# A change to a kernel

A Trainium2 kernel in Tile. Each change is traced through the code before it is run; then its result is given, and at the end why.

## The inputs

The reference program's inputs, by name, type and shape:

~~~text
L0_attn_X: float32 [4, 512, 512]
L0_attn_ln_w: float32 [512]
L0_attn_ln_b: float32 [512]
L0_attn_W_in: float32 [512, 1536]
L0_attn_W_out: float32 [512, 512]
L0_ffn_gate_w: float32 [512, 64]
L0_ffn_bias: float32 [64]
L0_ffn_w_gate: float32 [64, 512, 192]
L0_ffn_w_up: float32 [64, 512, 192]
L0_ffn_w_down: float32 [64, 192, 512]
L0_ffn_ws_gate: float32 [512, 192]
L0_ffn_ws_up: float32 [512, 192]
L0_ffn_ws_down: float32 [192, 512]
~~~

## The kernel

This version passes the check below. Parts that the changes do not touch are left out, as marked.

~~~python
import math
from contextlib import ExitStack
import concourse.bass as bass
import concourse.tile as tile
from concourse import mybir
from concourse.masks import make_identity
from concourse._compat import with_exitstack
F32 = mybir.dt.float32
BF = mybir.dt.bfloat16
U32 = mybir.dt.uint32
I32 = mybir.dt.int32
AF = mybir.ActivationFunctionType
ALU = mybir.AluOpType
AX = mybir.AxisListType
P = 128
B, S, D = 4, 512, 512
T = B * S
NT = T // P
TPB = S // P
DC = D // P
H, DH = 16, 32
HG = P // DH
NC = H // HG
ROT = DH // 2
E, K, F = 64, 6, 192
G, KG = 8, 4
EG = E // G
# ... lines 28 to 30 left out
EPS = 1e-5
SA, SB = 12, 8
XW = D + E
WS, WX = 2, 3
FC = F - P
GA = 6
# ... lines 37 to 43 stand in the diff
        if self.left:
            self.left.pop(0)[1]()
    def short(self):
        if self.left and self.left[0][0] < 1.0:
            self.take()
    def long(self, keep=0):
# ... lines 50 to 58 stand in the diff
    nc = tc.nc
    X = X.flatten_outer_dims()
    out = out.flatten_outer_dims()
    const = ctx.enter_context(tc.tile_pool(name="const", bufs=1))
    small = ctx.enter_context(tc.tile_pool(name="small", bufs=4))
    xp = ctx.enter_context(tc.tile_pool(name="xp", bufs=3))
    wp = ctx.enter_context(tc.tile_pool(name="wp", bufs=WS))
    dram = ctx.enter_context(tc.tile_pool(name="dram", bufs=1, space=bass.MemoryType.DRAM))
    gw = const.tile([P, DC, E], F32, name="gw")
    nc.scalar.dma_start(gw, gate_w.rearrange("(p c) e -> p c e", c=DC))
    bias_h = const.tile([P, E], F32, name="bias_h")
    nc.scalar.dma_start(bias_h, bias.partition_broadcast(P))
    nc.gpsimd.tensor_scalar(bias_h, bias_h, 0.5, None, ALU.add)
    wsgu = const.tile([P, 2, DC, F], F32, name="wsgu")
    wsd = const.tile([FH, 2, D], F32, name="wsd")
    lnw_b = const.tile([P, D], F32, name="lnw_b")
    lnb_b = const.tile([P, D], F32, name="lnb_b")
# ... lines 76 to 80 left out
    before = const.tile([P, P], BF, name="before")
    nc.gpsimd.affine_select(out=before, in_=ones, compare_op=ALU.is_gt, fill=0.0, base=0,
                            pattern=[[1, P]], channel_multiplier=-1)
    ones8 = const.tile([P, G, G], F32, name="ones8")
    nc.gpsimd.memset(ones8, 1.0)
    lower = const.tile([P, G, G], F32, name="lower")
    nc.gpsimd.affine_select(out=lower, in_=ones8, compare_op=ALU.is_gt, fill=0.0, base=0,
                            pattern=[[1, G], [-1, G]], channel_multiplier=0)
    digit_a = const.tile([P, SA, EG], BF, name="digit_a")
    nc.gpsimd.iota(digit_a, pattern=[[1, SA], [0, EG]], base=1, channel_multiplier=0,
                   allow_small_or_imprecise_dtypes=True)
    digit_b = const.tile([P, SB, EG], BF, name="digit_b")
    nc.gpsimd.iota(digit_b, pattern=[[1, SB], [0, EG]], base=0, channel_multiplier=0,
                   allow_small_or_imprecise_dtypes=True)
    part_1 = const.tile([P, 1], F32, name="part_1")
    nc.gpsimd.iota(part_1, pattern=[[0, 1]], base=1, channel_multiplier=1, allow_small_or_imprecise_dtypes=True)
    dump = const.tile([P, 1], F32, name="dump")
# ... lines 98 to 104 stand in the diff
                                pattern=[[-1, EG], [-EG, SA]], channel_multiplier=1)
        nc.vector.tensor_reduce(same, eyes, AX.X, ALU.max)
        band = once.tile([CAP, SA], BF, name="band")
        nc.vector.tensor_reduce(band, eyes.rearrange("p e a -> p a e"), AX.X, ALU.max)
        nc.gpsimd.memset(sel, 0.0)
        for b in range(SB):
# ... lines 111 to 141 stand in the diff
            nc.tensor.matmul(gu[:rows, :2 * F].rearrange("p (w f) -> p w f", w=2),
                             lhsT=bT[:, c, :], rhs=weights[:, :, c, :], start=c == 0, stop=c == DC - 1)
        sg = pool.tile([P, F], F32, tag="sg", name="sg")
        h = pool.tile([P, F], F32, tag="h", name="h")
        nc.scalar.activation(sg[:rows], gu[:rows, 0:F], AF.Tanh, scale=0.5)
        nc.vector.scalar_tensor_tensor(sg[:rows], sg[:rows], 1.0, gu[:rows, 0:F], ALU.add, ALU.mult)
        nc.vector.tensor_mul(h[:rows], sg[:rows], gu[:rows, F:2 * F])
        return h
    xn_d = [dram.tile([T + P, XW], F32, tag=f"xn_d{i}", name=f"xn_d{i}") for i in range(2)]
    total = [[dram.tile([T + P, D], F32, tag=f"total{i}{j}", name=f"total{i}{j}") if (i, j) != (1, 0) else out
              for j in range(2)] for i in range(2)]
    late_d = dram.tile([S, D], F32, tag="late_d", name="late_d")
    def clear(layer, tiles):
        done = [nc.sync.dma_start(total[layer][1][t * P:(t + 1) * P, :], zero[:, :D]).ins for t in tiles]
        if NT in tiles:
# ... lines 157 to 162 left out
    SENT = mybir.DependencyInfo(mybir.DependencyClass.Sync, mybir.DependencyReason.DATA)
    loaded = {}
    def load_pair(layer, n, extra):
# ... lines 166 to 171 left out
        return [lambda: nc.sync.dma_start(wg, w_gate[two].rearrange("t (p c) f -> p t c f", c=DC)),
                lambda: nc.sync.dma_start(wu, w_up[two].rearrange("t (p c) f -> p t c f", c=DC)),
                lambda: nc.sync.dma_start(wd, w_down[two].rearrange("t f d -> (t f) d").rearrange("(k p) d -> p k d", p=P))]
    def load_now(*args):
        for go in load_pair(*args):
            go()
    class Route:
        def __init__(self, layer):
            self.layer = layer
            self.before_g = const.tile([P, E], BF, tag=f"before{layer}", name="before_g")
            nc.vector.memset(self.before_g, 0.0)
            self.acc = const.tile([CAP, G, 2 * SB, EG], BF, tag="acc", name="acc")
            self.en = const.tile([CAP, E], U32, tag="en", name="en")
            self.stats, self.xn, self.xT, self.lgs, self.h, self.hT = {}, {}, {}, {}, {}, {}
            self.M, self.Ms, self.late = {}, {}, []
        def use(self, rp, psT, psM, xn_bufs, xt_bufs, span):
# ... lines 188 to 195 stand in the diff
            if g not in self.lgs:
                self.lgs[g] = self.rp.tile([P, TPB, E], F32, tag="lgs", name="lgs")
        def row(self, g, xs, i):
            t = g * TPB + i
            xn = self.rp.tile([P, D], F32, tag="xn", name="xn", bufs=self.xn_bufs)
            rs, off = self.stats.pop((g, i))
            nc.scalar.activation(xn.rearrange("p (c q) -> p q c", c=DC), xs[i].rearrange("p (q c) -> p q c", c=DC),
                                 AF.Identity, scale=rs, bias=off)
            nc.sync.dma_start(xn_d[self.layer][t * P:(t + 1) * P, 0:D], xn)
            self.xn[g, i] = xn
        def turn(self, g, i):
            xT = self.xp.tile([P, DC, P], F32, tag="xT", name="xT", bufs=self.xt_bufs)
            transposed(xT, self.xn.pop((g, i)), DC, P, P, self.psT, nc.scalar.copy)
            self.xT[g, i] = xT
        def score(self, g, i):
            lg = self.psM.tile([P, 512], F32, tag="ps", name="lg")
            for c in range(DC):
                nc.tensor.matmul(lg[:, :E], lhsT=self.xT[g, i][:, c, :], rhs=gw[:, c, :],
# ... lines 214 to 219 stand in the diff
                                           ALU.mult, ALU.add)
            gs = sb.rearrange("p t (g e) -> p (t g) e", g=G)
            m1 = rp.tile([P, TPB * G, 4], F32, tag="m1", name="m1", bufs=1)
            m2 = rp.tile([P, TPB * G, 4], F32, tag="m2", name="m2", bufs=1)
            mt = rp.tile([P, TPB * G, 2], F32, tag="mt", name="mt", bufs=1)
            nc.vector.tensor_tensor(m1, gs[:, :, 0:4], gs[:, :, 4:8], ALU.max)
            nc.vector.tensor_tensor(m2, gs[:, :, 0:4], gs[:, :, 4:8], ALU.min)
            for w in (2, 1):
                nc.vector.tensor_tensor(mt[:, :, 0:w], m1[:, :, 0:w], m1[:, :, w:2 * w], ALU.min)
# ... lines 229 to 234 stand in the diff
            own = grp.unsqueeze(3).to_broadcast([P, TPB, G, G])
            gt = rp.tile([P, TPB, G, G], F32, tag="gt", name="gt", bufs=1)
            eq = rp.tile([P, TPB, G, G], F32, tag="eq", name="eq", bufs=1)
            nc.vector.tensor_tensor(gt, other, own, ALU.is_gt)
            nc.vector.tensor_tensor(eq, other, own, ALU.is_equal)
            eqv = eq.rearrange("p t g j -> p t (g j)")
# ... lines 241 to 246 stand in the diff
            inn = rp.tile([P, TPB * G], F32, tag="inn", name="inn")
            off = rp.tile([P, TPB * G], F32, tag="off", name="off")
# ... lines 249 to 254 stand in the diff
            nc.vector.tensor_tensor(sx[:, :, :E].rearrange("p t (g e) -> p t g e", g=G),
# ... lines 256 to 261 stand in the diff
            nc.vector.memset(top[:, :, K:], BIG)
# ... lines 263 to 268 stand in the diff
            nc.vector.tensor_copy(Ms[:, 0, :], self.before_g)
            for i in range(1, TPB):
                nc.vector.tensor_add(Ms[:, i, :], Ms[:, i - 1, :], M[:, i - 1, :])
# ... lines 272 to 277 stand in the diff
            nc.vector.tensor_reduce(den, wt, AX.X, ALU.add)
            nc.vector.reciprocal(den, den)
            nc.vector.tensor_scalar(den, den, W_SCALE, None, ALU.mult)
            nc.vector.tensor_tensor(wt, wt, den.unsqueeze(2).to_broadcast([P, TPB, E]), ALU.mult)
            self.late.append((xn_d[self.layer][g * S:(g + 1) * S, D:XW].rearrange("(t p) e -> p t e", p=P), wt))
        def count(self, g):
            rp, M, Ms = self.rp, self.M.pop(g), self.Ms.pop(g)
            pp = self.psM.tile([P, 512], F32, tag="ps", name="pp")
            n = TPB * E
            nc.tensor.matmul(pp[:, :n], lhsT=before, rhs=M.rearrange("p t e -> p (t e)"), start=True, stop=False)
            nc.tensor.matmul(pp[:, :n], lhsT=ones, rhs=Ms.rearrange("p t e -> p (t e)"), start=False, stop=True)
            ppv = pp[:, :n].rearrange("p (t e) -> p t e", t=TPB)
            q = rp.tile([P, TPB, E], I32, tag="eq", name="q", bufs=1)
            nc.vector.tensor_copy(q, ppv)
            nc.vector.tensor_single_scalar(q, q, SB.bit_length() - 1, ALU.arith_shift_right)
            lo = rp.tile([P, TPB, E], BF, tag="lo", name="lo", bufs=1)
            nc.vector.scalar_tensor_tensor(lo, q, -float(SB), ppv, ALU.mult, ALU.add)
            nc.vector.scalar_tensor_tensor(M, ppv, float(CAP), M, ALU.is_lt, ALU.mult)
            hv = rp.tile([P, TPB, E], BF, tag="hv", name="hv", bufs=1)
            nc.vector.scalar_tensor_tensor(hv, q, 1.0, M, ALU.add, ALU.mult)
            self.hv, self.lo = hv, lo
        def digits(self, g, i):
            rp, n = self.rp, self.span
            hi, lo = [t[:, i:i + n, :].rearrange("p t (g e) -> p (t g) e", g=G) for t in (self.hv, self.lo)]
# ... lines 302 to 319 stand in the diff
                for q in range(h):
                    for j in range(n):
                        r = j * G + k * h + q
                        nc.tensor.matmul(ov[:, q].rearrange("p w e -> p (w e)"),
                                         lhsT=A[:, r].rearrange("p a e -> p (a e)"),
                                         rhs=V[:, r].rearrange("p w b -> p (w b)"), start=j == 0, stop=j == n - 1)
                to = self.acc[:, k * h:(k + 1) * h]
                if g + i == 0:
                    nc.vector.tensor_copy(to, ov)
                else:
                    nc.vector.tensor_tensor(to, ov, to, ALU.add)
        def finish(self):
            Z = self.rp.tile([CAP, 2, SB, G, EG], BF, tag="Z", name="Z", bufs=1)
# ... lines 333 to 351 left out
        def down(self, g, xs, i, to=None):
# ... lines 353 to 359 left out
        def store(self):
# ... lines 361 to 363 left out
    def experts(layer, en, extra, psA, psB, psD):
        with ExitStack() as s:
            ep = s.enter_context(tc.tile_pool(name=f"ep{layer}", bufs=2))
            rows = {}
# ... lines 368 to 374 left out
            def turn(e):
                bTs[e] = ep.tile([P, DC, CAP], F32, tag="bT", name="bT", bufs=4)
                transposed(bTs[e], rows[e], DC, P, CAP, psA, nc.vector.tensor_copy)
            def hidden(n):
                wg, wu, _ = loaded[layer, n]
# ... lines 380 to 420 left out
            turn(0)
            turn(1)
            for n in range(E // 2 + 1):
                for e in range(2 * n + GA, min(2 * n + GA + 2, E)):
                    load_rows(e)
                if n + 1 < E // 2:
                    turn(2 * n + 2)
                    turn(2 * n + 3)
                if n < E // 2:
                    hidden(n)
                if n > 0:
                    down(n - 1)
# ... lines 433 to 444 stand in the diff
            xs = []
            for t in range(NT):
                g, i = divmod(t, TPB)
                x = (rp if g == 0 else xp).tile([P, D], F32, tag=f"x{i}", name=f"x{i}", bufs=1 if g == 0 else 3)
                nc.sync.dma_start(x, X[t * P:(t + 1) * P, :])
                if i == 0:
                    xs.append([])
                xs[g].append(x)
                if t == TPB - 1:
                    nc.sync.dma_start(wsgu[:, 0], ws_gate.rearrange("(p c) f -> p c f", c=DC))
# ... lines 455 to 461 stand in the diff
                    route.row(0, xs[0], i)
                    route.turn(0, i)
                if i > 0:
                    route.score(0, i - 1)
            rest = [go for n in range(WS + WX) for go in load_pair(0, n, extra)]
            more = [lambda t=t: clear(0, (t,)) for t in range(NT + 1)]
            more += [lambda: nc.sync.dma_start(rope_sb, rope.rearrange("(i p) c -> p i c", p=P)),
                     lambda: nc.sync.dma_start(lnw_b, ln_w.partition_broadcast(P)),
                     lambda: nc.sync.dma_start(lnb_b, ln_b.partition_broadcast(P))]
            def some(n):
                for todo in (rest, more):
                    for _ in range(min(n, len(todo))):
                        todo.pop(0)()
            for g in range(B):
# ... lines 476 to 482 left out
                for i in range(TPB + 1):
                    if i > 0 and g < B - 1:
                        route.turn_h(g, i - 1)
                    if i < TPB and g < B - 1:
                        route.turn(g + 1, i)
                        route.gate(g, i)
                        route.score(g + 1, i)
                        if i + 1 < TPB:
                            route.row(g + 1, xs[g + 1], i + 1)
                    route.store()
                    some(1)
                    if i == TPB - 1:
                        route.count(g)
                    if i > 0 and g < B - 1:
# ... lines 497 to 509 stand in the diff
                if i > 0:
                    route.turn_h(B - 1, i - 1)
                    route.down(B - 1, xs[B - 1], i - 1, late_d[(i - 1) * P:i * P, :])
            route.store()
    win = []
    for n in range(4):
        if n % 2 == 0:
            slot = wp.tile([P, 4608], F32, tag="w", name="w")
        win.append(slot[:, n % 2 * DC * D:(n % 2 + 1) * DC * D].rearrange("p (c f) -> p c f", c=DC))
        src = W_out if n == 3 else W_in[:, n * D:(n + 1) * D]
        nc.sync.dma_start(win[n], src.rearrange("(c p) f -> p c f", p=P))
    with ExitStack() as s:
        qp = s.enter_context(tc.tile_pool(name="qp", bufs=2))
        ap = s.enter_context(tc.tile_pool(name="ap", bufs=2))
# ... lines 524 to 584 stand in the diff
                    nc.tensor.matmul(pq, lhsT=lTs[i][:, c, :], rhs=win[n][:, c, :],
                                     start=c == 0, stop=c == DC - 1)
                if n == 2:
                    nc.scalar.copy(v[b][:, i, :], pq)
                    return
                qk = ap.tile([P, H, DH], F32, tag="qk", name="qk")
# ... lines 591 to 596 stand in the diff
                    nc.vector.tensor_tensor(
                        rt[:, :, o:ROT:2], qk[:, :, 1 - o:ROT:2],
                        sinb[:, o:ROT:2].unsqueeze(1).to_broadcast([P, H, ROT // 2]), ALU.mult)
                nc.vector.tensor_tensor(qk[:, :, 0:ROT], qk[:, :, 0:ROT], cosb, ALU.mult)
                nc.vector.tensor_add(qk[:, :, 0:ROT], qk[:, :, 0:ROT], rt)
            def heads(i, n):
                to = (qT, kT)[n][b][:, :, i * P:(i + 1) * P]
                if n == 0:
# ... lines 605 to 615 stand in the diff
                if i + 1 < TPB:
                    pieces.append((0.5, lambda i=i: turn(i + 1)))
                pieces.append((3.4, lambda i=i: proj(i, 2)))
# ... lines 619 to 651 stand in the diff
                    pieces.append((0.3, lambda i=i: route.turn_h(b, i - 1)))
                pieces.append((4.3, lambda i=i: gated(i)))
                if i + 1 < TPB:
# ... lines 655 to 678 stand in the diff
            for c in range(NC):
                for q in range(TPB):
                    scs = [psS.tile([P, 2, S], F32, tag="sc", name="sc") for _ in range(2)]
                    for j in range(HG):
                        rows = slice(j * DH, (j + 1) * DH)
                        nc.tensor.matmul(scs[j // 2][:, j % 2, :], lhsT=qT[b][rows, c, q * P:(q + 1) * P],
                                         rhs=kT[b][rows, c, :], start=True, stop=True)
# ... lines 686 to 691 stand in the diff
                                             bias=nmq[:, q, j * DH + c:j * DH + c + 1],
                                             accum_out=sm[:, q, j, c:c + 1])
                    pieces.long(keep)
            nc.scalar.activation(sm, sm, AF.Ln)
            nc.vector.tensor_tensor(nmv[:, :, :, 0:NC], nmv[:, :, :, 0:NC], sm, ALU.subtract)
        def rows_of_sums(b):
            nmT[b] = qp.tile([P, S], F32, tag="nmT", name="nmT", bufs=1)
            ps = psT.tile([P, 512], F32, tag="ps", name="ps_m")
            for q in range(TPB):
                nc.tensor.transpose(ps[:, q * P:(q + 1) * P], nmq[:, q, :], ident)
            nc.scalar.copy(nmT[b], ps)
        def context(b, pieces, room):
            cx = {}
            def scores(c, kt):
                scs = [psS.tile([P, 2, S], F32, tag="sc", name="sct") for _ in range(2)]
                for j in range(HG):
                    rows = slice(j * DH, (j + 1) * DH)
                    nc.tensor.matmul(scs[j // 2][:, j % 2, :], lhsT=kT[b][rows, c, kt * P:(kt + 1) * P],
                                     rhs=qT[b][rows, c, :], start=True, stop=False)
                for j in range(HG):
                    rows = slice(j * DH, j * DH + NC)
# ... lines 713 to 720 left out
            def values(c, kt, pTs):
                if kt == 0:
                    if room:
                        cx[c] = psT.tile([P, 512], F32, tag="ps", name="cx")
                    elif c % 2 == 0:
                        both = psS.tile([P, 2, S], F32, tag="sc", name="cx")
                        cx[c], cx[c + 1] = both[:, 0, :], both[:, 1, :]
                for j in range(HG):
                    h = c * HG + j
                    nc.tensor.matmul(cx[c][j * DH:(j + 1) * DH, :], lhsT=v[b][:, kt, h * DH:(h + 1) * DH],
                                     rhs=pTs[j // 2][:, j % 2, :], start=kt == 0, stop=kt == TPB - 1)
                if kt == TPB - 1:
                    nc.vector.tensor_copy(qT[b][:, c, :], cx.pop(c))
            held = None
            for c in range(NC):
                for kt in range(TPB):
                    scs = scores(c, kt)
                    pieces.short()
                    pTs = exps(scs)
# ... lines 740 to 789 stand in the diff
                work.take()
                work.take()
            if b + 2 == B:
# ... lines 793 to 803 stand in the diff
            p[1]()
        load_now(1, 1, None)
    with ExitStack() as s:
        extra = s.enter_context(tc.tile_pool(name="wx1", bufs=WX))
        for n in range(WS, WS + WX):
            load_now(1, n, extra)
        psA = s.enter_context(tc.tile_pool(name="psA1", bufs=2, space=bass.MemoryType.PSUM))
        psB = s.enter_context(tc.tile_pool(name="psB1", bufs=2, space=bass.MemoryType.PSUM))
        psD = s.enter_context(tc.tile_pool(name="psD1", bufs=4, space=bass.MemoryType.PSUM))
        with ExitStack() as f:
            g = B - 1
            route.use(f.enter_context(tc.tile_pool(name="rp2", bufs=1)), psA, psD, TPB, TPB, TPB)
            for tiles in ((0, 1), (2, 3)):
                route.begin(g, xs[g], tiles)
                for i in tiles:
                    route.row(g, xs[g], i)
            for i in range(TPB + 1):
                if i < TPB:
                    route.turn(g, i)
                if i > 0:
                    route.score(g, i - 1)
            route.choose(g)
            for i in range(TPB):
                route.gate(g, i)
                route.turn_h(g, i)
                if i > 0:
# ... lines 830 to 835 stand in the diff
            route.store()
        experts(1, route.en, extra, psA, psB, psD)
        for t in range(NT):
            rows = slice(t * P, (t + 1) * P)
            nc.gpsimd.dma_start(out[rows, :], total[1][1][rows, :], accum_op=ALU.add, max_dma_last_dim=D)
# ... lines 841 to 843 left out
def _rope_table():
    import numpy as np
    f = np.float32
    inv = f(1.0) / np.power(f(10000.0), np.arange(0, ROT, 2, dtype=f) / f(ROT)).astype(f)
    ang = np.arange(S, dtype=f)[:, None] * inv[None, :]
# ... lines 849 to 851 left out
def kernel(**inputs):
# ... lines 853 to 861 left out
    for name, a in given.items():
        arrays[f"in_{name}_dram"] = a
        args.append(nc.dram_tensor(f"in_{name}_dram", a.shape, _mybir.dt.from_np(a.dtype), kind="ExternalInput").ap())
    args.append(nc.dram_tensor("out_0_dram", (B, S, D), _mybir.dt.float32, kind="ExternalOutput").ap())
# ... lines 866 to 869 left out
~~~

## The check

Each version is built for the chip and then run in the instruction-level simulator with its race detector on. The run must end, and the outputs must be finite and agree with the reference within bounds. A version can fail by a data race, a semaphore race, a deadlock, NaN or inf, wrong values, a read of memory that it has not written, or a refusal by the build. The simulator fills memory that was never written with NaN and refuses most reads of bytes that still belong to an earlier tile. Tile gives a tile its slot at its first write; tiles of one tag take their slots in the order in which the code first writes them, while other ready work may be reordered; a deadlock over slots is found when the kernel is built. The race detector takes semaphore waits and drains, with what follows from them, as order. Queue order serves between TensorE's matmuls and transposes, except in the row-tile case below; on another engine it does not order a compute instruction's write after an earlier compute instruction's read, whatever the distance. It also counts as data races, when nothing orders them, two engines on one PSUM bank and 32-partition quadrant, reads included; two matmuls from different row tiles of one tiling mode into one bank and quadrant; and two Pool instructions in which different Q7 cores both read or both write the same 16 partitions, the cores being counted from each operand's start partition. A wait on an engine's compute instruction covers its earlier compute instructions. Most reads of SBUF or PSUM bytes last written under another tensor's name are refused, padding included.

## Change 1, to the kernel above

~~~diff
--- before.py
+++ after.py
@@ -37,7 +37,7 @@
 W_SCALE = 0.25 * 2.5
 class Pieces:
     def __init__(self):
-        self.left = []
+        self.left, self.deferred, self.later = [], [], []
     def add(self, pieces):
         self.left.extend(pieces)
     def take(self):
@@ -50,9 +50,16 @@
         if sum(p[0] >= 1.0 for p in self.left) > keep:
             self.short()
             self.take()
+    def flush(self, n=0):
+        todo, self.deferred = self.deferred + self.later[:n], []
+        del self.later[:n]
+        for go in todo:
+            go()
     def all(self):
         while self.left:
             self.take()
+            self.flush()
+        self.flush(len(self.later))
 @with_exitstack
 def macaron_kernel(ctx: ExitStack, tc: tile.TileContext, X, ln_w, ln_b, W_in, W_out, gate_w, bias,
                    w_gate, w_up, w_down, ws_gate, ws_up, ws_down, rope, out):
@@ -98,7 +105,15 @@
     nc.gpsimd.iota(dump, pattern=[[0, 1]], base=T + 1, channel_multiplier=1, allow_small_or_imprecise_dtypes=True)
     same = const.tile([CAP, EG], BF, name="same")
     sel = const.tile([CAP, SB, SA, SB], BF, name="sel")
+    pick = const.tile([P, NC, P], F32, name="pick")
     with tc.tile_pool(name="once", bufs=1) as once:
+        pick1 = once.tile([P, NC, P], F32, name="pick1")
+        nc.gpsimd.memset(pick1, 1.0)
+        nc.gpsimd.memset(pick, 0.0)
+        for j in range(HG):
+            nc.gpsimd.affine_select(out=pick[j * DH:j * DH + DH], in_=pick1[j * DH:j * DH + DH],
+                                    compare_op=ALU.is_equal, fill=0.0, base=0,
+                                    pattern=[[-1, NC], [0, P]], channel_multiplier=1)
         eyes = once.tile([CAP, EG, SA], BF, name="eyes")
         nc.gpsimd.affine_select(out=eyes, in_=ones[:CAP, :EG * SA].rearrange("p (e a) -> p e a", e=EG),
                                 compare_op=ALU.is_equal, fill=0.0, base=0,
@@ -111,31 +126,38 @@
             nc.gpsimd.tensor_copy(sel[:, b, :, b], band)
     zero = const.tile([P, XW], F32, name="zero")
     nc.gpsimd.memset(zero, 0.0)
-    def norm_stats(rows, own=""):
-        n = len(rows)
-        def stat(name, *dims, dtype=F32):
-            return small.tile([P, n, *dims], dtype, tag=name + own, name=name)
-        st, mv, v, c, rs = stat("st", 6), stat("mv", 2), stat("v"), stat("c"), stat("rs")
-        half = stat("half", dtype=I32)
+    def row_stats(rows, own=""):
+        mv = small.tile([P, len(rows), 2], F32, tag="mv" + own, name="mv")
         for i, r in enumerate(rows):
-            nc.vector.bn_stats(st[:, i, :], r)
-            nc.vector.bn_aggr(mv[:, i, :], st[:, i, :])
-        nc.vector.tensor_scalar(v, mv[:, :, 1], EPS, None, ALU.add)
+            st = small.tile([P, 6], F32, tag="st", name="st")
+            nc.vector.bn_stats(st, r)
+            nc.vector.bn_aggr(mv[:, i, :], st)
+        return mv
+    def rsqrt(v, n):
+        c, rs = (small.tile([P, n], F32, tag=f"{t}{n}", name=t) for t in ("c", "rs"))
+        half = small.tile([P, n], I32, tag=f"half{n}", name="half")
         nc.vector.tensor_single_scalar(half, v.bitcast(I32), 1, ALU.arith_shift_right)
         nc.vector.tensor_scalar(rs.bitcast(I32), half, -1.0, float(0x5f3759df), ALU.mult, ALU.add)
         for _ in range(3):
             nc.vector.scalar_tensor_tensor(c, rs, -0.5, rs, ALU.mult, ALU.mult)
             nc.vector.tensor_mul(c, c, v)
             nc.vector.scalar_tensor_tensor(rs, c, 1.5, rs, ALU.add, ALU.mult)
-        return mv, rs
-    def normalize(dst, src, mv, rs, i):
-        nc.vector.tensor_scalar(dst, src, mv[:, i, 0:1], rs[:, i:i + 1], ALU.subtract, ALU.mult)
+        return rs
+    def norm_stats(mv, n):
+        v = small.tile([P, n], F32, tag=f"v{n}", name="v")
+        nc.vector.tensor_scalar(v, mv[:, :, 1], EPS, None, ALU.add)
+        return rsqrt(v, n)
+    def both_stats(mv, n):
+        v = small.tile([P, 2, n], F32, tag=f"vv{n}", name="vv")
+        nc.vector.tensor_scalar(v[:, 0], mv[:, :, 1], EPS, None, ALU.add)
+        nc.vector.tensor_scalar(v[:, 1], mv[:, :, 1], 1.0 + EPS, EPS * EPS, ALU.mult, ALU.add)
+        return rsqrt(v.rearrange("p w n -> p (w n)"), 2 * n)
     def transposed(dst, src, n, w, rows, pool, copy):
         ps = pool.tile([P, 512], F32, tag="ps", name="ps_t")
         view = ps[:w, :n * rows].rearrange("p (c r) -> p c r", c=n)
         for c in range(n):
             nc.tensor.transpose(view[:, c, :], src[:, c * w:(c + 1) * w], ident[:rows, :rows])
-        copy(dst, view)
+        return copy(dst, view)
     def gate_up(bT, weights, rows, psum, pool):
         gu = psum.tile([P, 512], F32, tag="ps", name="gu")
         for c in range(DC):
@@ -188,8 +210,11 @@
             self.rp, self.psT, self.psM, self.span = rp, psT, psM, span
             self.xn_bufs, self.xt_bufs, self.xp = xn_bufs, xt_bufs, rp
         def begin(self, g, xs, tiles=range(TPB)):
-            mv, rs = norm_stats([xs[i] for i in tiles], "r")
-            off = small.tile([P, len(tiles)], F32, tag="off", name="off")
+            self.ready(g, row_stats([xs[i] for i in tiles], "r"), tiles)
+        def ready(self, g, mv, tiles=range(TPB)):
+            n = len(tiles)
+            rs = norm_stats(mv, n)
+            off = small.tile([P, n], F32, tag="off", name="off")
             self.begun = nc.vector.scalar_tensor_tensor(off, mv[:, :, 0], -1.0, rs, ALU.mult, ALU.mult).ins
             for k, i in enumerate(tiles):
                 self.stats[g, i] = rs[:, k:k + 1], off[:, k:k + 1]
@@ -214,6 +239,9 @@
                                  start=c == 0, stop=c == DC - 1)
             nc.scalar.activation(self.lgs[g][:, i, :], lg[:, :E], AF.Tanh, scale=0.5)
         def choose(self, g):
+            for _ in self.choices(g):
+                pass
+        def choices(self, g):
             rp, tanhs = self.rp, self.lgs[g]
             sb = rp.tile([P, TPB, E], F32, tag="sb", name="sb", bufs=1)
             nc.vector.scalar_tensor_tensor(sb, tanhs, 0.5, bias_h.unsqueeze(1).to_broadcast([P, TPB, E]),
@@ -229,6 +257,7 @@
                 nc.vector.tensor_tensor(m1[:, :, 0:w], m1[:, :, 0:w], m1[:, :, w:2 * w], ALU.max)
                 nc.vector.tensor_tensor(m2[:, :, 0:w], m2[:, :, 0:w], m2[:, :, w:2 * w], ALU.max)
                 nc.vector.tensor_tensor(m2[:, :, 0:w], m2[:, :, 0:w], mt[:, :, 0:w], ALU.max)
+            yield
             grp = rp.tile([P, TPB, G], F32, tag="grp", name="grp")
             nc.vector.tensor_add(grp.rearrange("p t g -> p (t g)"), m1[:, :, 0], m2[:, :, 0])
             other = grp.unsqueeze(2).to_broadcast([P, TPB, G, G])
@@ -241,6 +270,7 @@
             nc.vector.tensor_tensor(
                 eqv, eqv, lower.rearrange("p g j -> p (g j)").unsqueeze(1).to_broadcast([P, TPB, G * G]),
                 ALU.mult)
+            yield
             nc.vector.tensor_add(gt, gt, eq)
             rank = rp.tile([P, TPB, G], F32, tag="rank", name="rank")
             nc.vector.tensor_reduce(rank, gt, AX.X, ALU.add)
@@ -249,6 +279,7 @@
             rankf = rank.rearrange("p t g -> p (t g)")
             nc.vector.tensor_scalar(inn, rankf, float(KG), None, ALU.is_lt)
             nc.vector.tensor_scalar(off, rankf, float(KG), NEG, ALU.is_ge, ALU.mult)
+            yield
             nc.vector.tensor_tensor(gs, gs, inn.unsqueeze(2).to_broadcast([P, TPB * G, EG]), ALU.mult)
             sx = rp.tile([P, TPB, E + 8 - K], F32, tag="gt", name="sx", bufs=1)
             nc.vector.memset(sx[:, :, E:], BIG)
@@ -256,6 +287,7 @@
                                     sb.rearrange("p t (g e) -> p t g e", g=G),
                                     off.rearrange("p (t g) -> p t g", t=TPB).unsqueeze(3).to_broadcast([P, TPB, G, EG]),
                                     ALU.add)
+            yield
             top = rp.tile([P, TPB, 8], F32, tag="top", name="top")
             for i in range(TPB):
                 nc.vector.max(top[:, i, :], sx[:, i, :E])
@@ -263,6 +295,7 @@
             sy = rp.tile([P, TPB, E + 8 - K], F32, tag="eq", name="sy", bufs=1)
             for i in range(TPB):
                 nc.vector.match_replace(sy[:, i, :], top[:, i, :], sx[:, i, :], 0.5 * BIG)
+            yield
             M = rp.tile([P, TPB, E], BF, tag="M", name="M", bufs=2)
             nc.vector.tensor_tensor(M, sx[:, :, :E], sy[:, :, :E], ALU.not_equal)
             Ms = rp.tile([P, TPB, E], BF, tag="Ms", name="Ms", bufs=2)
@@ -272,6 +305,7 @@
             if g < NT // TPB - 1:
                 nc.vector.tensor_add(self.before_g, Ms[:, TPB - 1, :], M[:, TPB - 1, :])
             self.M[g], self.Ms[g] = M, Ms
+            yield
             wt = rp.tile([P, TPB, E], F32, tag="sb", name="wt", bufs=1)
             nc.vector.scalar_tensor_tensor(wt, tanhs, 1.0, M, ALU.add, ALU.mult)
             den = rp.tile([P, TPB], F32, tag="den", name="den")
@@ -302,18 +336,21 @@
             A = rp.tile([P, n * G, SA, EG], BF, tag="A", name="A", bufs=1)
             nc.vector.tensor_tensor(A, hi.unsqueeze(2).to_broadcast([P, n * G, SA, EG]),
                                     digit_a.unsqueeze(1).to_broadcast([P, n * G, SA, EG]), ALU.is_equal)
-            L = rp.tile([P, n * G, SB, EG], BF, tag="L", name="L", bufs=1)
+            self.L = L = rp.tile([P, n * G, SB, EG], BF, tag="L", name="L", bufs=1)
             nc.vector.tensor_tensor(L, lo.unsqueeze(2).to_broadcast([P, n * G, SB, EG]),
                                     digit_b.unsqueeze(1).to_broadcast([P, n * G, SB, EG]), ALU.is_equal)
-            V = rp.tile([P, n * G, 2, SB * EG], BF, tag="V", name="V", bufs=1)
-            Lf = L.rearrange("p t b e -> p t (b e)")
+            self.A = A
+        def tokens(self, g, i):
+            n = self.span
+            V = self.rp.tile([P, n * G, 2, SB * EG], BF, tag="V", name="V", bufs=1)
+            Lf = self.L.rearrange("p t b e -> p t (b e)")
             nc.scalar.activation(V[:, :, 0, :], Lf, AF.Copy, scale=part_1)
             for j in range(n):
                 r = slice(j * G, (j + 1) * G)
                 nc.scalar.activation(V[:, r, 1, :], Lf[:, r, :], AF.Copy, scale=float(g * TPB + i + j))
-            self.AV = A, V
+            self.V = V
         def spread(self, g, i):
-            (A, V), n, h = self.AV, self.span, G // 2
+            A, V, n, h = self.A, self.V, self.span, G // 2
             for k in range(2):
                 o = self.psM.tile([P, 512], F32, tag="ps", name="o")
                 ov = o[:CAP].rearrange("p (g w e) -> p g w e", g=h, e=EG)
@@ -433,12 +470,21 @@
                     if n + WS + WX - 1 < E // 2:
                         load_now(layer, n + WS + WX - 1, extra)
     ctx.enter_context(tc.manual_schedule(engines={mybir.EngineType.PE}))
+    xas = {}
+    def load(b, i):
+        x = xp.tile([P, D], F32, tag=f"x{i}", name=f"x{i}")
+        rows = slice((b * TPB + i) * P, (b * TPB + i + 1) * P)
+        nc.sync.dma_start(x, total[0][0][rows, :])
+        for more in (total[0][1][rows, :], late_d[i * P:(i + 1) * P, :])[:1 + (b == B - 1)]:
+            nc.gpsimd.dma_start(x, more, accum_op=ALU.add, max_dma_last_dim=D)
+        xas.setdefault(b, []).append(x)
     with ExitStack() as s:
         extra = s.enter_context(tc.tile_pool(name="wx0", bufs=WX))
         psA = s.enter_context(tc.tile_pool(name="psA", bufs=2, space=bass.MemoryType.PSUM))
         psB = s.enter_context(tc.tile_pool(name="psB", bufs=2, space=bass.MemoryType.PSUM))
         psD = s.enter_context(tc.tile_pool(name="psD", bufs=4, space=bass.MemoryType.PSUM))
         late = s.enter_context(tc.tile_pool(name="late", bufs=1))
+        late2 = s.enter_context(tc.tile_pool(name="late2", bufs=1))
         with ExitStack() as f:
             rp = f.enter_context(tc.tile_pool(name="rp0", bufs=2))
             f.enter_context(tc.manual_schedule(engines={mybir.EngineType.SP}))
@@ -455,7 +501,7 @@
                     nc.sync.dma_start(wsgu[:, 1], ws_up.rearrange("(p c) f -> p c f", c=DC))
                     nc.sync.dma_start(wsd, ws_down.rearrange("(c p) d -> p c d", p=FH))
             route = Route(0)
-            route.use(rp, psA, psD, 2, 2 * TPB, 2)
+            route.use(rp, psA, psD, 2, TPB + 1, 2)
             route.begin(0, xs[0])
             for i in range(TPB + 1):
                 if i < TPB:
@@ -497,13 +543,17 @@
                         route.down(g, xs[g], i - 1)
                 for i in range(0, TPB, route.span):
                     route.digits(g, i)
+                    route.tokens(g, i)
                     route.spread(g, i)
             route.finish()
             route.store()
             some(len(more))
         experts(0, route.en, extra, psA, psB, psD)
         with ExitStack() as f:
-            route.use(f.enter_context(tc.tile_pool(name="rp3", bufs=TPB)), psA, psD, 1, 1, 1)
+            f.enter_context(tc.manual_schedule(engines={mybir.EngineType.SP}))
+            route.use(late2, psA, psD, 1, 1, 1)
+            for i in range(TPB):
+                load(0, i)
             for i in range(TPB + 1):
                 if i < TPB:
                     route.gate(B - 1, i)
@@ -524,61 +574,48 @@
         rp = s.enter_context(tc.tile_pool(name="rp1", bufs=1))
         psS = s.enter_context(tc.tile_pool(name="psS", bufs=3, space=bass.MemoryType.PSUM))
         psT = s.enter_context(tc.tile_pool(name="psT", bufs=2, space=bass.MemoryType.PSUM))
-        s.enter_context(tc.manual_schedule(engines={mybir.EngineType.Activation}))
+        s.enter_context(tc.manual_schedule(engines={mybir.EngineType.Activation, mybir.EngineType.DVE}))
         route = Route(1)
         route.use(rp, psT, psT, 1, 3, 2)
-        pick1 = ap.tile([P, NC, P], F32, tag="qk", name="pick1")
-        nc.gpsimd.memset(pick1, 1.0)
-        pick = qp.tile([P, NC, P], F32, name="pick", bufs=1)
-        nc.gpsimd.memset(pick, 0.0)
-        for j in range(HG):
-            nc.gpsimd.affine_select(out=pick[j * DH:j * DH + DH], in_=pick1[j * DH:j * DH + DH],
-                                    compare_op=ALU.is_equal, fill=0.0, base=0,
-                                    pattern=[[-1, NC], [0, P]], channel_multiplier=1)
         nmq = qp.tile([P, TPB, P], F32, name="nmq", bufs=1)
-        nc.gpsimd.memset(nmq, 0.0)
+        nc.vector.memset(nmq, 0.0)
         nmv = nmq.rearrange("p q (j r) -> p q j r", j=HG)
-        xs, stats, qT, kT, v, nmT, rowed = {}, {}, {}, {}, {}, {}, {}
-        def collect(b, i):
-            x = xp.tile([P, D], F32, tag=f"x{i}", name=f"x{i}")
-            rows = slice((b * TPB + i) * P, (b * TPB + i + 1) * P)
-            nc.sync.dma_start(x, total[0][0][rows, :])
-            for more in (total[0][1][rows, :], late_d[i * P:(i + 1) * P, :])[:1 + (b == B - 1)]:
-                odd = ap.tile([P, D], F32, tag="odd", name="odd")
-                nc.sync.dma_start(odd, more)
-                nc.vector.tensor_add(x, x, odd)
-            xs.setdefault(b, []).append(x)
+        xs, stats, qT, kT, v, nmT, keyed = xas, {}, {}, {}, {}, {}, {}
+        work = Pieces()
         def places(b):
             qT[b] = qp.tile([P, DC, S], F32, tag="qT", name="qT")
             kT[b] = qp.tile([P, DC, S], F32, tag="kT", name="kT")
             v[b] = qp.tile([P, TPB, D], F32, tag="v", name="v")
-        def first(b, tiles):
-            mv, rs = norm_stats([xs[b][i] for i in tiles], "f")
-            off, up = (small.tile([P, len(tiles)], F32, tag=t, name=t) for t in ("foff", "up"))
-            nc.vector.scalar_tensor_tensor(off, mv[:, :, 0], -1.0, rs, ALU.mult, ALU.mult)
-            nc.vector.tensor_scalar(up, rs, 1.0, None, ALU.add)
+        def first(b, mv, tiles):
+            n = len(tiles)
+            rs = both_stats(mv, n)
+            off, up = (small.tile([P, n], F32, tag=f"{t}{n}", name=t) for t in ("foff", "up"))
+            nc.vector.scalar_tensor_tensor(off, mv[:, :, 0], -1.0, rs[:, 0:n], ALU.mult, ALU.mult)
+            nc.vector.tensor_scalar(up, rs[:, 0:n], 1.0, None, ALU.add)
             for k, i in enumerate(tiles):
-                stats[b, i] = [t[:, k:k + 1] for t in (rs, off, up)]
-        def norm(b, i):
-            rs, off, up = stats[b, i]
-            nc.scalar.activation(v[b][:, i, :], xs[b][i], AF.Identity, scale=rs, bias=off)
-            nc.scalar.activation(xs[b][i], xs[b][i], AF.Identity, scale=up, bias=off)
-        def second(b, tiles):
-            mv, rs = norm_stats([v[b][:, i, :] for i in tiles], "s")
-            for k, i in enumerate(tiles):
-                stats[b, i] = mv[:, k:k + 1], rs[:, k:k + 1]
-        def qkv(b, lead=True):
-            ls, lns, lTs, qks = [v[b][:, i, :] for i in range(TPB)], {}, {}, {}
+                stats[b, i] = mv[:, k, 0:1], rs[:, n + k:n + k + 1], off[:, k:k + 1], up[:, k:k + 1]
+        def summed(b):
+            held = []
+            for tiles in ((0, 1), (2, 3)):
+                work.later.append(lambda tiles=tiles: held.append(row_stats([xs[b][i] for i in tiles], "f")))
+            for k, tiles in enumerate(((0, 1), (2, 3))):
+                work.later.append(lambda k=k, tiles=tiles: first(b, held[k], tiles))
+        def qkv(b):
+            lns, lTs, qks = {}, {}, {}
             def row(i):
-                l, (mv, rs) = ls[i], stats[b, i]
+                if b == 0:
+                    first(b, row_stats(xs[b][i:i + 1], "f"), (i,))
+                while (b, i) not in stats:
+                    work.flush(1)
+                m, rr, _, _ = stats[b, i]
                 lns[i] = ap.tile([P, D], F32, tag="row", name="ln")
-                nc.vector.scalar_tensor_tensor(lns[i], l, mv[:, 0, 0:1], lnw_b, ALU.subtract, ALU.mult)
-                return nc.vector.scalar_tensor_tensor(lns[i], lns[i], rs[:, 0:1], lnb_b, ALU.mult, ALU.add).ins
+                nc.vector.scalar_tensor_tensor(lns[i], xs[b][i], m, lnw_b, ALU.subtract, ALU.mult)
+                nc.vector.scalar_tensor_tensor(lns[i], lns[i], rr, lnb_b, ALU.mult, ALU.add)
             def turn(i):
                 lTs[i] = ap.tile([P, DC, P], F32, tag="lT", name="lT")
                 transposed(lTs[i], lns.pop(i), DC, P, P, psT, nc.scalar.copy)
             def proj(i, n):
-                if n == 0 and lead and i + 1 < TPB:
+                if n == 0 and i + 1 < TPB:
                     row(i + 1)
                 pq = psT.tile([P, 512], F32, tag="ps", name="pq")
                 for c in range(DC):
@@ -591,6 +628,8 @@
                 rt = ap.tile([P, H, ROT], F32, tag="rt", name="rt")
                 qks[i, n] = qk.rearrange("p h d -> p (h d)")
                 nc.scalar.copy(qks[i, n], pq)
+                work.deferred.append(lambda: turned(i, qk, rt))
+            def turned(i, qk, rt):
                 cosb = rope_sb[:, i, 0:ROT].unsqueeze(1).to_broadcast([P, H, ROT])
                 sinb = rope_sb[:, i, ROT:2 * ROT]
                 for o in range(2):
@@ -605,11 +644,10 @@
                     transposed(to, qks.pop((i, n)), DC, P, P, psT, lambda d, f: nc.scalar.activation(
                         d, f, AF.Copy, scale=1.0 / math.sqrt(DH)))
                 else:
-                    transposed(to, qks.pop((i, n)), DC, P, P, psT, nc.scalar.copy)
-            if not lead:
-                rowed[b] = row
-            pieces = [(0.1, lambda: row(0))] if lead else []
-            pieces.append((0.5, lambda: turn(0)))
+                    keyed[b] = transposed(to, qks.pop((i, n)), DC, P, P, psT, nc.scalar.copy).ins
+                    _, _, off, up = stats[b, i]
+                    nc.scalar.activation(xs[b][i], xs[b][i], AF.Identity, scale=up, bias=off)
+            pieces = [(0.1, lambda: row(0)), (0.5, lambda: turn(0))]
             for i in range(TPB):
                 pieces.append((3.4, lambda i=i: proj(i, 0)))
                 pieces.append((3.4, lambda i=i: proj(i, 1)))
@@ -619,33 +657,40 @@
                 pieces.append((0.5, lambda i=i: heads(i, 0)))
                 pieces.append((0.5, lambda i=i: heads(i, 1)))
             return pieces
-        def project(b, then=None):
+        def project(b):
             def part(q):
                 po = psT.tile([P, 512], F32, tag="ps", name="po")
                 for c in range(NC):
                     nc.tensor.matmul(po, lhsT=qT[b][:, c, q * P:(q + 1) * P], rhs=win[3][:, c, :],
                                      start=c == 0, stop=c == NC - 1)
                 nc.vector.tensor_add(xs[b][q], xs[b][q], po)
-                if then is not None:
-                    norm(then, q)
-                    if q % 2:
-                        second(then, (q - 1, q))
             return [(3.4, lambda q=q: part(q)) for q in range(TPB)]
+        def begun(b):
+            held = []
+            for tiles in ((0, 1), (2, 3)):
+                work.later.append(lambda tiles=tiles: held.append(row_stats([xs[b][i] for i in tiles], "r")))
+            for k, tiles in enumerate(((0, 1), (2, 3))):
+                work.later.append(lambda k=k, tiles=tiles: route.ready(b, held[k], tiles))
         def behind(b, then=None):
             def scored(i):
                 route.score(b, i)
                 if i + 1 < TPB:
                     route.row(b, xs[b], i + 1)
                 else:
-                    route.choose(b)
+                    steps = route.choices(b)
+                    work.later[:0] = [lambda: next(steps, None)] * 7 + [route.store]
             def gated(i):
                 route.store()
                 if i > 0:
                     route.down(b, xs[b], i - 1)
                 route.gate(b, i)
                 if i > 1 and then is not None:
-                    collect(then, i - 2)
-            pieces = [(0.5, lambda: route.turn(b, 0))]
+                    load(then, i - 2)
+            def first_row():
+                while (b, 0) not in route.stats:
+                    work.flush(1)
+                route.row(b, xs[b], 0)
+            pieces = [(0.1, first_row), (0.5, lambda: route.turn(b, 0))]
             for i in range(TPB):
                 pieces.append((1.4, lambda i=i: scored(i)))
                 if i > 0:
@@ -655,24 +700,26 @@
                     pieces.append((0.5, lambda i=i: route.turn(b, i + 1)))
             def last():
                 route.down(b, xs[b], TPB - 1)
+                while b not in route.M:
+                    work.flush(1)
                 route.store()
                 route.count(b)
+                if then is not None:
+                    load(then, 2)
+                    load(then, 3)
             def spread(i):
                 if i > 0:
                     route.spread(b, i - route.span)
                 if i < TPB:
                     route.digits(b, i)
-                if then is not None:
-                    if i == 0:
-                        collect(then, 2)
-                        collect(then, 3)
-                        first(then, (0, 1))
-                    elif i == 2:
-                        first(then, (2, 3))
+                if i == 0 and then is not None:
+                    summed(then)
             pieces.append((0.3, lambda: route.turn_h(b, TPB - 1)))
             pieces.append((1.7, last))
             for i in range(0, TPB + 1, route.span):
                 pieces.append((0.6, lambda i=i: spread(i)))
+                if i < TPB:
+                    pieces.append((1.0, lambda i=i: route.tokens(b, i)))
             return pieces
         def sums(b, pieces, keep):
             sm = qp.tile([P, TPB, HG, NC], F32, tag="sm", name="sm")
@@ -686,6 +733,7 @@
                     for pair in range(2):
                         nc.vector.tensor_reduce(nmv[:, q, 2 * pair:2 * pair + 2, c], scs[pair], AX.X, ALU.max,
                                                 negate=True)
+                    pieces.flush(2)
                     pieces.short()
                     for j in range(HG):
                         nc.scalar.activation(scs[j // 2][:, j % 2, :], scs[j // 2][:, j % 2, :], AF.Exp,
@@ -740,50 +788,34 @@
                     if held is not None:
                         values(*held)
                     pieces.long()
+                    pieces.flush(2)
                     held = (c, kt, pTs)
             values(*held)
-        work = Pieces()
         places(0)
-        work.add(qkv(0, False))
-        last = None
+        work.add(qkv(0))
         for i in range(TPB):
-            with ExitStack() as f:
-                if last is not None:
-                    f.enter_context(tc.issue_after(last))
-                collect(0, i)
-                first(0, (i,))
-                norm(0, i)
-                second(0, (i,))
-                last = rowed[0](i)
-        for i in range(TPB):
-            with tc.issue_after(last):
-                collect(1, i)
-        work.all()
-        with tc.issue_after(last):
-            first(1, range(TPB))
-            places(1)
-            for i in range(TPB):
-                norm(1, i)
-            second(1, range(TPB))
-        mark = small.tile([P, 1], F32, tag="mark", name="mark")
-        started = nc.vector.tensor_copy(mark, kT[0][:, DC - 1, S - 1:S]).ins
+            load(1, i)
+        while work.left:
+            work.take()
+            work.flush()
+        summed(1)
+        places(1)
         for ins in clear(1, range(NT + 1)):
-            tc.add_manual_dep(ins, started.name, SENT, reason="behind the loads of the sums")
+            tc.add_manual_dep(ins, keyed[0].name, SENT, reason="behind the loads of the sums")
         rest = (1.0, lambda: None)
         for b in range(B):
             if b > 0:
                 if b + 1 < B:
                     places(b + 1)
-                work.add(project(b - 1, b + 1 if b + 1 < B else None))
+                work.add(project(b - 1))
+                work.add([(0.1, lambda b=b: begun(b - 1))])
             if b + 1 < B:
                 work.add(qkv(b + 1))
             if b == B - 1:
-                work.add([rest, (1.0, lambda: (route.begin(b - 1, xs[b - 1]), route.row(b - 1, xs[b - 1], 0))), rest])
-                work.add(behind(b - 1))
+                work.add([rest, rest])
+            if b > 0:
+                work.add(behind(b - 1, b + 2 if b + 2 < B else None)[:1 if b < B - 1 else None])
             sums(b, work, 2)
-            if 0 < b < B - 1:
-                route.begin(b - 1, xs[b - 1])
-                route.row(b - 1, xs[b - 1], 0)
             if b < B - 1:
                 work.all()
             else:
@@ -793,11 +825,10 @@
                 load_now(1, 0, None)
             rows_of_sums(b)
             if b == 0:
-                work.add([(0.1, lambda i=i: collect(2, i)) for i in range(TPB)])
-                work.add([rest] * 4 + [(0.1, lambda: first(2, range(TPB)))])
+                work.add([(0.1, lambda i=i: load(2, i)) for i in range(TPB)])
+                work.add([rest] * 4 + [(0.1, lambda: summed(2))])
             elif b < B - 1:
-                work.add([rest, rest])
-                work.add(behind(b - 1, b + 2 if b + 2 < B else None))
+                work.add(behind(b - 1, b + 2 if b + 2 < B else None)[1:])
             context(b, work, b in (0, B - 1))
             work.all()
         for p in project(B - 1):
@@ -830,6 +861,7 @@
                     route.down(g, xs[g], i - 1)
             route.count(g)
             route.digits(g, 0)
+            route.tokens(g, 0)
             route.down(g, xs[g], TPB - 1)
             route.spread(g, 0)
             route.finish()
~~~

### Trace

1. Hunks in order.
 - `Pieces` gains `deferred`, `later` and `flush`.
 - `pick` moves to `const` (2 KiB), with `pick1` in `once`.
 - `norm_stats` splits into `row_stats`, `rsqrt`, `norm_stats` and `both_stats`, with tags by `n`.
 - `transposed` returns its copy.
 - `begin` splits off `ready`; `choose` becomes the generator `choices` with six `yield`s.
 - `digits` splits off `tokens`.
 - `load` replaces `collect`: accumulating gpsimd DMAs into tags `x{i}`.
 - The `late2` pool replaces `rp3`; the xT count goes from 8 to 5.
 - DVE becomes manually scheduled.
 - `first` and `row` work from x directly; the x update moves into `heads(i, 1)`.
 - Rope work is deferred; `begun`, `summed` and the choice steps go through `later`.
 - `clear(1)` hangs on `keyed[0]`.

2. `both_stats`: is the double normalisation still right? With r = 1/sqrt(var+e), the first norm has variance var/(var+e). The second factor times r is 1/sqrt(var + e*var + e*e), which is `mv*(1+EPS) + EPS*EPS`. x + (x-m)r = x(1+r) - mr, matching `up` and `off`. The columns n+k of `rs` hold the second half. It closes.

3. Rotation in `small` (4 slots). Batch 0 makes four each of `mvf`, `rs2`, `foff1` and `up1`, all read within its own qkv. Later batches make two each of `mvf`, `foff2` and `up2`. `summed(2)` runs in context 0, after `work.all()` has finished qkv(1), so its slots are released by earlier instructions. No cycle.

4. Does x change before its statistics? `row(0)` flushes until `(b, 0)` is in `stats`. For b > 0 that needs three entries of `later` to have run: both `row_stats`, then the first `first`. `heads(i, 1)`, the writer of x, comes after them, and `row(i)` has read x by then. DVE to ACT is tracked by Tile. Closed.

5. Deferred rope: can `heads` read `qk` unrotated? `proj(i, 1)` weighs 3.4, so only the last `take` of `long`, `all` or the plain loop for batch 0, which flushes after each take, reaches it. `sums` then calls `pieces.flush(2)` before the next `short`. At the change to `all()`, `proj(i, 2)` still stands before `heads(i, 0)`, and a flush follows that take. It closes. The slots of `qk` are freed by the `heads` of i before `proj(i+1, 0)`.

6. `late2` with one buffer: `gate(i)` issues its matmuls into `gu`, then `turn_h(i-1)` transposes the previous h. The DVE write of h(i) waits for those transposes, but PE does not need h(i) before the next trip. DVE is not manual there, so no cycle.

7. `load`: the sync DMA writes x and the accumulate adds to it. The Trainium skill's DMA page requires the earlier completion semaphore between them and accumulation from GpSimd; Tile supplies the wait and the call is `nc.gpsimd`. `load(3, i-2)` comes after `down(1-1, i-2)` and the `route.store()` that follows it, so the reused slot has had its last reader issued. `pick` is written in full by memset before the selects, which start at partitions 0, 32, 64 and 96.

8. Choice steps. `scored(3)` puts seven `next(steps, None)` and `route.store` at the front of `later`. By the yields: next 1 makes m1/m2, 2 eq, 3 inn/off, 4 sx, 5 top/sy, 6 M, Ms and `self.M[g]`, and 7 makes `wt`, `den` and the append to `late`. Does everything that needs them follow?

9. Run context(1) with `behind(0, 3)[1:]`. Each trip does `short`, then `long`, then `flush(2)`.
 - Trip 0: turn 0, scored 0. Trip 1: gated 0.
 - Trip 2: turn 1, scored 1. Trip 3: turn_h 0, gated 1.
 - Trips 4 and 5: the same for 2.
 - Trip 6: turn 3, scored 3, and the flush runs nexts 1 and 2.
 - Trip 7: turn_h 2, gated 3, and the flush runs nexts 3 and 4.
 - Trip 8: turn_h 3, then `last`.

10. In `last`, `while b not in route.M: work.flush(1)` runs nexts 5 and 6. `route.M[b]` is now set and the loop ends with next 7 undone. Then `route.count(b)` runs, with `nc.vector.scalar_tensor_tensor(M, ppv, float(CAP), M, ALU.is_lt, ALU.mult)`. That overwrites the tile which the generator still holds as `M`.

11. The `flush(2)` of trip 8 then runs next 7: `scalar_tensor_tensor(wt, tanhs, 1.0, M, ALU.add, ALU.mult)`. DVE is in manual order, and Tile orders this read after that write, so `wt` sees the capped mask on every schedule. Before the change, `choose` made `wt` and `den` before `count`, from all six chosen experts. The last batch keeps that order, through `choose`.

12. Does the cap bite? `A` has SA*EG = 96 columns into `o[:CAP]`, so CAP = 96. T*K/E = 2048*6/64 = 192 picks per expert on average, against 96 places. Batch 1 of layer 1 starts near 48 earlier picks and ends near 96. Batch 2 runs from about 96 to 144. Many tokens lose some of their six experts, and late in batch 2 many lose all.

13. For a partly dropped token, `den` sums fewer terms, and the kept weights come out too large, up to several times. For a wholly dropped token `den` is 0, `nc.vector.reciprocal(den, den)` gives inf, and `wt * den` is 0 * inf = NaN, which `route.store` sends to `xn_d`. Is that row used? No expert keeps that token, so by the index lists it is not gathered, though the inf and NaN exist in `den`, `wt` and DRAM.

14. Batch 2 in sums(3) has the same pieces, with `flush(2)` at the top of each trip. The nexts before `last` depend on the trips, but `scored(3)`, `gated(3)` and `last` are again three successive big takes with two flushes between. Four nexts are run, then two by the loop, and `count` again precedes next 7. If the tail after `sums` is reached, flushes could only be fewer.

15. Weighing. Statistics, deferred rope, slots and the DMA accumulation close. The order of `count` before the weight step is certain. It yields inf and NaN on the way for tokens with no kept expert, and finite but wrong weights for the rest. The non-finite values arise during the run, ahead of the output comparison, so they are forecast as the first failure; plain wrong values stand second, should only outputs be inspected.

Verdict before the run: it produces NaN or inf (chance of passing: 6 in 100).

### Result

The version produced NaN or inf.

~~~text
NonfiniteError: den_7279 has 47 nonfinite elements, 9.1796875%
~~~

## Trying a fix

Steps 10 to 13 found this: `den_7279` is the [P, TPB] tile `den`, 512 elements, 47 of them nonfinite. The repair publishes `self.M[g]` after the weights, so the wait in `last` covers next 7 before `count` caps `M`.

~~~diff
--- before.py
+++ after.py
@@ -305,5 +305,4 @@
             if g < NT // TPB - 1:
                 nc.vector.tensor_add(self.before_g, Ms[:, TPB - 1, :], M[:, TPB - 1, :])
-            self.M[g], self.Ms[g] = M, Ms
             yield
             wt = rp.tile([P, TPB, E], F32, tag="sb", name="wt", bufs=1)
@@ -315,4 +314,5 @@
             nc.vector.tensor_tensor(wt, wt, den.unsqueeze(2).to_broadcast([P, TPB, E]), ALU.mult)
             self.late.append((xn_d[self.layer][g * S:(g + 1) * S, D:XW].rearrange("(t p) e -> p t e", p=P), wt))
+            self.M[g], self.Ms[g] = M, Ms
         def count(self, g):
             rp, M, Ms = self.rp, self.M.pop(g), self.Ms.pop(g)
~~~

The loop in `last` now ends only after next 7, so `den` sums all six chosen experts. `choose` keeps its instruction order, and no tile or byte is added. `wt` takes the `sb` slot whose readers precede it, and the following `route.store` finds it in `late`. The queued `route.store` then likely finds nothing left. The main risk is a race that the nonfinite value hid, since much of the change rests on left-out lines. Chance of passing: 82 in 100.

The patched version passed the check.

By the printed lines `wt` and `den` now precede `count`, and the pass, without the nonfinite `den`, bears out the cause. The patch cures the fault, not merely its report; the patched version was not run on a chip. The loop in `last` may now run three steps where it ran two, so the weight step gives up its place after `count`. The wait in `last` was another place to mend. That the queued `route.store` finds nothing left is a guess at left-out lines, marked likely.

## Why change 1 failed

The deciding rule comes from the code: a generator resumes only when called, and the weights need `M` uncapped. The entry in `route.M` showed that the mask existed, not that its last reader in `choices` had been issued. Before the change these lines were protected by `choose`, which finished `wt` and `den` before `count`. A chip would be harmed (not run), since DVE follows the same order and partly dropped tokens get inflated weights.

The trace in hindsight. The forecast was right. Steps 10 and 11 decided it, on the yield count of step 8 and the trips of step 9, and recounting confirms them. The picks also hold: 2048 x 6 / 64 = 192 per expert, 48 per batch. Step 15's "finite but wrong weights for the rest" is too wide: a token that loses no pick keeps its mask and its right weights, and only partly dropped tokens get wrong finite ones.

Step 12 rested on an average load; its "many lose all" late in batch 2 was an estimate. The message is consistent with such tokens but does not name the batch. Step 13's claim that the dropped row is not gathered rests on left-out lines of `finish` and stays open. Its NaN in `wt` was not reached in the failing run, which reported `den` first. The wrong finite weights share this cause, and the order in the patched version no longer produces them.

To carry over. When a straight function becomes a generator drained in pieces, check that the caller's wait condition marks the last step that reads a tile, not the step that publishes it, before any code that overwrites the tile in place.
